# A change to a kernel

A Trainium2 kernel in Tile for eight cores. Each change is traced through the code before it is run; then its result is given, and at the end why.

## The inputs

From the reference program:

~~~python
kernel_name = 'mk_macaron_d2_jaxref_r8_ea7215'
~~~

The reference program's inputs, by name, type and shape, before any split over the cores:

~~~text
L0_attn_x: bfloat16 [8, 512, 128]
L0_attn_Wq: bfloat16 [128, 128]
L0_attn_Wk: bfloat16 [128, 128]
L0_attn_Wv: bfloat16 [128, 128]
L0_attn_Wo: bfloat16 [128, 128]
L0_attn_bo: bfloat16 [128]
L0_ffn_Wr: bfloat16 [128, 32]
L0_ffn_br: bfloat16 [32]
L0_ffn_Wg_s: bfloat16 [128, 64]
L0_ffn_bg_s: bfloat16 [64]
L0_ffn_Wu_s: bfloat16 [128, 64]
L0_ffn_bu_s: bfloat16 [64]
L0_ffn_Wd_s: bfloat16 [64, 128]
L0_ffn_bd_s: bfloat16 [128]
L0_ffn_Wg: bfloat16 [32, 128, 64]
L0_ffn_bg: bfloat16 [32, 64]
L0_ffn_Wu: bfloat16 [32, 128, 64]
L0_ffn_bu: bfloat16 [32, 64]
L0_ffn_Wd: bfloat16 [32, 64, 128]
L0_ffn_bd: bfloat16 [32, 128]
L1_attn_w_qkv: bfloat16 [128, 384]
L1_attn_w_out: bfloat16 [128, 128]
L1_attn_b_out: bfloat16 [128]
L1_attn_gamma: bfloat16 [128]
L1_attn_beta: bfloat16 [128]
L1_ffn_W1: bfloat16 [8, 128, 512]
L1_ffn_b1: bfloat16 [8, 512]
L1_ffn_W2: bfloat16 [8, 512, 128]
L1_ffn_b2: bfloat16 [8, 128]
L1_ffn_Wr: bfloat16 [128, 8]
L1_ffn_br: bfloat16 [8]
~~~

## The kernel

This version passes the check below.

~~~python
from contextlib import nullcontext
import concourse.bass as bass
from concourse import mybir
F32 = mybir.dt.float32
BF = mybir.dt.bfloat16
I32 = mybir.dt.int32
ACT = mybir.ActivationFunctionType
ALU = mybir.AluOpType
AX = mybir.AxisListType
NT = 4
T = 512
TH = 256
STAGES = 6
RS8 = 0.35355339059327373
SMAX = 64.0
LAG = 3
SPEC = 8
def input_shard_spec():
    return {"L0_attn_x": (("core_a", "core_b", "hbm"), None, None)}
def kernel(tc, ins, outs):
    nc = tc.nc
    out = outs[0]
    row = lambda ap: ap.rearrange("(o e) -> o e", o=1)
    with (
        tc.sbuf_pool(name="const", bufs=1) as cp,
        tc.sbuf_pool(name="work", bufs=2) as wp,
        tc.psum_pool(name="pbig", bufs=3) as pbig,
        tc.psum_pool(name="pacc", bufs=1) as pacc,
        tc.psum_pool(name="pmisc", bufs=1) as pmisc,
        tc.tile_pool(name="dram", bufs=2, space=bass.MemoryType.DRAM) as dp,
    ):
        xb = cp.tile([128, NT, 128], BF, name="xb")
        xsrc = ins["L0_attn_x"][0].rearrange("(t p) d -> p t d", p=128)
        nc.sync.dma_start(out=xb[:, 0:2, :], in_=xsrc[:, 0:2, :])
        nc.scalar.dma_start(out=xb[:, 2:4, :], in_=xsrc[:, 2:4, :])
        junk = cp.tile([1, 1], F32, name="junk")
        junk0 = cp.tile([1, 1], F32, name="junk0")
        onej = cp.tile([1, 1], F32, name="onej")
        nc.vector.memset(junk0[:], 0.0)
        nc.scalar.activation(out=junk[:], in_=junk0[:], func=ACT.Silu)
        wr = cp.tile([128, 32], BF, name="wr")
        br = cp.tile([1, 32], BF, name="br")
        wg = cp.tile([128, 33, 64], BF, name="wg")
        wu = cp.tile([128, 33, 64], BF, name="wu")
        wd = cp.tile([128, 17, 128], BF, name="wd")
        bd = cp.tile([33, 128], BF, name="bd")
        def ld0(q):
            nc.sync.dma_start(out=wg[:, 8 * q:8 * q + 8, :], in_=ins["L0_ffn_Wg"][8 * q:8 * q + 8].rearrange("e h i -> h e i"))
            nc.scalar.dma_start(out=wu[:, 8 * q:8 * q + 8, :], in_=ins["L0_ffn_Wu"][8 * q:8 * q + 8].rearrange("e h i -> h e i"))
        def ld0d(q):
            nc.sync.dma_start(out=wd[:, 4 * q:4 * q + 4, :], in_=ins["L0_ffn_Wd"][8 * q:8 * q + 8].rearrange("(p e) i d -> (e i) p d", e=2))
        nc.sync.dma_start(out=wr[:], in_=ins["L0_ffn_Wr"][:, :])
        nc.scalar.dma_start(out=br[:], in_=row(ins["L0_ffn_br"][:]))
        wgp = cp.tile([128, 33, 64], BF, name="wgp")
        wup = cp.tile([128, 33, 64], BF, name="wup")
        ld0(0)
        for i, (w, nme) in enumerate(((wgp, "bg"), (wup, "bu"))):
            (nc.sync, nc.scalar)[i].dma_start(out=w[127:128, 0:32, :], in_=ins["L0_ffn_" + nme].rearrange("(o e) i -> o e i", o=1))
            nc.sync.dma_start(out=w[127:128, 32, :], in_=row(ins["L0_ffn_" + nme + "_s"][:]))
        ld0(1)
        ld0d(0)
        ld0(2)
        ld0(3)
        ld0d(1)
        nc.sync.dma_start(out=bd[0:32, :], in_=ins["L0_ffn_bd"][:, :])
        nc.sync.dma_start(out=bd[32:33, :], in_=row(ins["L0_ffn_bd_s"][:]))
        nc.sync.dma_start(out=wg[:, 32, :], in_=ins["L0_ffn_Wg_s"][:, :])
        nc.sync.dma_start(out=wu[:, 32, :], in_=ins["L0_ffn_Wu_s"][:, :])
        ld0d(2)
        ld0d(3)
        nc.sync.dma_start(out=wd[0:64, 16, :], in_=ins["L0_ffn_Wd_s"][:, :])
        wqk_raw = cp.tile([128, 4, 128], BF, name="wqk_raw")
        for i, nme in enumerate(["Wq", "Wk", "Wv", "Wo"]):
            nc.sync.dma_start(out=wqk_raw[:, i, :], in_=ins["L0_attn_" + nme][:, :])
        wv0, wo0 = wqk_raw[:, 2, :], wqk_raw[:, 3, :]
        bo0 = cp.tile([1, 128], BF, name="bo0")
        nc.sync.dma_start(out=bo0[:], in_=row(ins["L0_attn_bo"][:]))
        w1 = cp.tile([128, 8, 512], BF, name="w1")
        w1r = cp.tile([128, 8, 512], BF, name="w1r")
        w1p = w1
        w2 = cp.tile([128, 8, 4, 128], BF, name="w2")
        wr1 = cp.tile([128, 8], BF, name="wr1")
        wr1r = cp.tile([128, 8], BF, name="wr1r")
        wr1p = cp.tile([128, 8], BF, name="wr1p")
        b2 = cp.tile([8, 128], BF, name="b2")
        wqkv1 = cp.tile([128, 384], BF, name="wqkv1")
        qkv4 = wqkv1.rearrange("p (g j c d) -> p g j c d", g=4, j=4, c=3)
        wv1 = cp.tile([128, 16, 8], BF, name="wv1")
        wo1 = cp.tile([128, 128], BF, name="wo1")
        bo1 = cp.tile([1, 128], BF, name="bo1")
        gam = cp.tile([128, 128], BF, name="gam")
        bet = cp.tile([128, 128], BF, name="bet")
        identf = cp.tile([128, 128], F32, name="identf")
        mk = cp.tile([128, 16, 8], BF, name="mk")
        zz = cp.tile([128, 128], BF, name="zz")
        wqp = cp.tile([128, 2, 4, 4, 32], BF, name="wqp")
        wqp1 = cp.tile([128, 2, 4, 4, 32], BF, name="wqp1")
        qkc = cp.tile([128, 3], F32, name="qkc")
        ti = cp.tile([128, 3, 4, 8], F32, name="ti")
        pts = [cp.tile([128, 4, 2, 16, 32], BF, name="pts%d" % i) for i in range(3)]
        sel8 = cp.tile([8, 8, 128], BF, name="sel8")
        ident = cp.tile([128, 128], BF, name="ident")
        lmat = cp.tile([128, 128], BF, name="lmat")
        e127 = cp.tile([1, 128], BF, name="e127")
        ones = cp.tile([128, 128], BF, name="ones")
        zer = cp.tile([1, 128], BF, name="zer")
        mhalf = cp.tile([128, 2, 1], F32, name="mhalf")
        nc.vector.memset(ones[:], 1.0)
        nc.gpsimd.affine_select(out=ident[:], in_=ones[:], pattern=[[-1, 128]], base=0, channel_multiplier=1,
                                compare_op=ALU.is_equal, fill=0.0)
        lsel = nc.gpsimd.affine_select(out=lmat[:], in_=ident[:], pattern=[[0, 128]], base=127, channel_multiplier=-1,
                                compare_op=ALU.is_gt, fill=-1.0)
        nc.vector.memset(lmat[:, 127:128], 0.0)
        nc.vector.memset(e127[:], 0.0)
        nc.vector.memset(e127[:, 127:128], 1.0)
        nc.vector.memset(mhalf[:], -0.5)
        nc.vector.memset(zer[:], 0.0)
        x = [cp.tile([128, 2, 128], F32, name="x%d" % h) for h in range(2)]
        xnf = [cp.tile([128, 2, 128], BF, name="xnf%d" % h) for h in range(2)]
        for h in range(2):
            nc.vector.memset(xnf[h][:, :, 127:128], 1.0)
        def w_tile(shape, dt, name, h, bufs=1):
            return wp.tile(shape, dt, tag="%s_%d" % (name, h), name="%s_%d" % (name, h), bufs=bufs)
        def urgent(f):
            def g(*args, **kw):
                with tc.high_priority():
                    return f(*args, **kw)
            return g
        pows = []
        wbs = []
        stts = []
        tps = []
        def stats(src, h):
            st = w_tile([128, 2, 6], F32, "st", h)
            mv = w_tile([128, 2, 2], F32, "mv", h)
            rs = w_tile([128, 2, 1], F32, "rs", h)
            for t in range(2):
                nc.vector.bn_stats(out=st[:, t, :], in_=src[:, t, :])
            for t in range(2):
                nc.vector.bn_aggr(out=mv[:, t, :], in_=st[:, t, :])
            nc.vector.tensor_scalar(out=rs[:], in0=mv[:, :, 1:2], scalar1=1e-5, scalar2=None, op0=ALU.add)
            pows.append(nc.gpsimd.tensor_tensor(out=rs[:], in0=rs[:], in1=mhalf[:], op=ALU.pow))
            return mv, rs
        @urgent
        def ln(src, w, h, perm=False):
            mv, rs = stats(src, h)
            xn = w_tile([128, 2, 128], BF, "xn", h) if w == 128 else xnf[h]
            tp = pmisc.tile([128, 2, 128], BF, tag="misc", name="tp")
            xT = w_tile([128, TH], BF, "xT", h)
            for t in range(2):
                nc.vector.tensor_scalar(out=xn[:, t, 0:w], in0=src[:, t, 0:w], scalar1=mv[:, t, 0:1], scalar2=rs[:, t, 0:1],
                                        op0=ALU.subtract, op1=ALU.mult)
                tps.append(nc.tensor.transpose(tp[:, t, :], xn[:, t, :], ident[:]))
            nc.scalar.copy(out=xT[:], in_=tp[:].rearrange("p t d -> p (t d)"))
            if not perm:
                return xn, xT
            xq = w_tile([128, TH], BF, "xq", h)
            nc.vector.tensor_copy(out=xq[:].rearrange("p (b a r) -> p b a r", b=4, a=4),
                                  in_=tp[:].rearrange("p t d -> p (t d)").rearrange("p (r a b) -> p b a r", a=4, b=4))
            return xn, xT, xq
        def zero_acc(ps, r):
            nc.tensor.matmul(ps, lhsT=zer[:], rhs=r, start=True, stop=False, skip_group_check=True)
        def mm(o, l, r):
            nc.tensor.matmul(o, lhsT=l, rhs=r, start=False, stop=False, skip_group_check=True)
        wrp = cp.tile([128, 2, 32], BF, name="wrp")
        def prep0(q):
            n = 8 if q < 4 else 1
            s = slice(8 * q, 8 * q + n)
            ps = pbig.tile([128, 2, 8, 64], F32, tag="big", name="pw")
            for i, w in enumerate((wg, wu)):
                nc.tensor.matmul(ps[:, i, 0:n].rearrange("p e i -> p (e i)"), lhsT=lmat[:], rhs=w[:, s, :].rearrange("p e i -> p (e i)"), start=True, stop=True)
            nc.scalar.copy(out=wgp[0:127, s, :], in_=ps[0:127, 0, 0:n])
            nc.scalar.copy(out=wup[0:127, s, :], in_=ps[0:127, 1, 0:n])
        def prepr():
            ps = pmisc.tile([128, 32], F32, tag="misc", name="pr")
            nc.tensor.matmul(ps[:], lhsT=lmat[:], rhs=wr[:], start=True, stop=False)
            nc.tensor.matmul(ps[:], lhsT=e127[:], rhs=br[:], start=False, stop=True)
            nc.vector.tensor_copy(out=wrp[:, 0, :], in_=ps[:])
            nc.vector.tensor_tensor(out=wrp[:, 1, :], in0=ps[:], in1=wrp[:, 0, :], op=ALU.subtract)
        @urgent
        def router0(xTs, h):
            n = len(xTs)
            tag = h if n == 1 else 2
            lg = pmisc.tile([128, 2 * n, 32], F32, tag="misc", name="lg")
            for t in range(2 * n):
                for i in range(2):
                    nc.tensor.matmul(lg[:, t, :], lhsT=xTs[t // 2][:, t % 2 * 128:(t % 2 + 1) * 128], rhs=wrp[:, i, :], start=i == 0, stop=i == 1)
            lgs = w_tile([128, 2 * n, 32], F32, "lgs", tag)
            aff = w_tile([128, 2 * n, 32], F32, "aff", tag)
            msk = w_tile([128, 2 * n, 32], F32, "msk", tag)
            m8 = w_tile([128, 2 * n, 8], F32, "m8", tag)
            ww = w_tile([128, 2 * n, 33], BF, "ww", tag)
            sm = w_tile([128, 2 * n, 1], F32, "sm", tag)
            nc.scalar.activation(out=aff[:], in_=lg[:], func=ACT.Tanh, scale=0.5)
            nc.vector.tensor_copy(out=lgs[:], in_=lg[:])
            for t in range(2 * n):
                nc.vector.max(out=m8[:, t, :], in_=lgs[:, t, :])
            nc.vector.tensor_tensor(out=msk[:], in0=lgs[:], in1=m8[:, :, 7:8].to_broadcast([128, 2 * n, 32]), op=ALU.is_ge)
            nc.vector.scalar_tensor_tensor(out=aff[:], in0=aff[:], scalar=1.0, in1=msk[:], op0=ALU.add, op1=ALU.mult)
            nc.vector.reduce_sum(out=sm[:], in_=aff[:], axis=AX.X)
            nc.vector.tensor_scalar(out=sm[:], in0=sm[:], scalar1=2e-9, scalar2=None, op0=ALU.add)
            nc.vector.reciprocal(out=sm[:], in_=sm[:])
            nc.vector.memset(ww[:, :, 32:33], 0.5)
            nc.vector.scalar_tensor_tensor(out=ww[:, :, 0:32], in0=aff[:], scalar=0.5, in1=sm[:].to_broadcast([128, 2 * n, 32]),
                                           op0=ALU.mult, op1=ALU.mult)
            wtp = pmisc.tile([33, 2 * n, 128], BF, tag="misc", name="wtp")
            for t in range(2 * n):
                nc.tensor.transpose(wtp[:, t, :], ww[:, t, :], ident[:])
            res = []
            for i in range(n):
                wT = w_tile([33, TH], BF, "wT", h + i)
                nc.vector.tensor_copy(out=wT[:], in_=wtp[:, 2 * i:2 * i + 2].rearrange("p t d -> p (t d)"))
                wsc = dp.tile([32, TH], BF, tag="wsc%d" % (h + i), name="wsc")
                nc.sync.dma_start(out=wsc[:], in_=wT[0:32, :])
                wb = w_tile([128, 16, TH], BF, "wb", h + i)
                for q in range(2):
                    for e in range(2):
                        wbs.append(nc.sync.dma_start(out=wb[64 * e:64 * e + 64, 8 * q:8 * q + 8, :],
                                                     in_=wsc[:].rearrange("(p e) (o t) -> e o p t", e=2, o=1)[e, :, 8 * q:8 * q + 8, :].to_broadcast([64, 8, TH])))
                res.append((xTs[i], wT, wb))
            return res
        def ffn0_pre(src, h):
            return router0([ln(src, 127, h)[1]], h)[0]
        def ffn0_main(src, h, pre, last, pool_q, pe_after=None, act_after=None):
            xT, wT, wb = pre
            acc = pacc.tile([128, 2, 128], F32, tag="acc", name="acc")
            hs = [None] * 9
            def up(q):
                P, n = (128, 2) if q < 8 else (64, 1)
                gu = pbig.tile([128, 2, 2, TH], F32, tag="big", name="gu")
                with (tc.issue_after(pe_after) if pe_after is not None else nullcontext()):
                    for i, w in enumerate((wgp, wup)):
                        for j in range(n):
                            l = w[:, 4 * q + 2 * j:4 * q + 2 * j + 2, :].rearrange("p a b -> p (a b)") if q < 8 else w[:, 32, :]
                            nc.tensor.matmul(gu[0:P, i, j, :], lhsT=l, rhs=xT[:], start=True, stop=True)
                s = wp.tile([128, 2, TH], BF, tag="s", name="s", bufs=3)
                hh = wp.tile([128, 2, TH], BF, tag="h", name="h", bufs=12)
                with (tc.issue_after(act_after) if act_after is not None else nullcontext()):
                    nc.scalar.activation(out=s[0:P, 0:n], in_=gu[0:P, 0, 0:n], func=ACT.Silu)
                nc.vector.tensor_tensor(out=hh[0:P, 0:n], in0=gu[0:P, 1, 0:n], in1=s[0:P, 0:n], op=ALU.mult)
                hs[q] = hh
                last["s"] = s
            def down(q):
                P, n = (128, 2) if q < 8 else (64, 1)
                hh = hs[q]
                h2 = wp.tile([128, 2, TH], BF, tag="h2", name="h2", bufs=5)
                if q < 8:
                    eng = nc.gpsimd if q in pool_q else nc.vector
                    r = eng.tensor_tensor(out=h2[:], in0=wb[:, 2 * q:2 * q + 2, :], in1=hh[:], op=ALU.mult)
                    if eng is nc.gpsimd:
                        last["pool"] = r
                else:
                    nc.vector.tensor_scalar(out=h2[0:P, 0], in0=hh[0:P, 0], scalar1=0.5, scalar2=None, op0=ALU.mult)
                for j in range(n):
                    for t in range(2):
                        mm(acc[:, t, :], h2[0:P, j, t * 128:(t + 1) * 128], wd[0:P, 2 * q + j, :])
            order = [0, 1, 2, 3, 4, 5, 6, 8, 7]
            for i in range(9 + LAG):
                if i < 9:
                    up(order[i])
                if i == LAG - 1:
                    zero_acc(acc[:].rearrange("p t d -> p (t d)"), xT[0:1, :])
                    for t in range(2):
                        mm(acc[:, t, :], wT[:, t * 128:(t + 1) * 128], bd[:])
                if i >= LAG:
                    down(order[i - LAG])
                yield
            with tc.high_priority():
                nc.vector.tensor_tensor(out=x[h][:], in0=acc[:], in1=src, op=ALU.add)
        def vtok(V, xT, wv, h):
            ps = pmisc.tile([128, 2, 128], F32, tag="misc", name="vps")
            for t in range(2):
                nc.tensor.matmul(ps[:, t, :], lhsT=xT[:, t * 128:(t + 1) * 128], rhs=wv, start=True, stop=True)
            nc.vector.tensor_copy(out=V[:, 2 * h:2 * h + 2, :, 0:8], in_=ps[:].rearrange("p t (h d) -> p t h d", h=16))
        def proj(oT, wo, bo):
            ps = pmisc.tile([128, 2, 128], F32, tag="misc", name="ops")
            for t in range(2):
                nc.tensor.matmul(ps[:, t, :], lhsT=oT[:, t * 128:(t + 1) * 128], rhs=wo, start=True, stop=False)
                nc.tensor.matmul(ps[:, t, :], lhsT=ones[0:1, :], rhs=bo[:], start=False, stop=True)
            return ps
        qT0 = cp.tile([128, 4, T], BF, name="qT0")
        kT0 = cp.tile([128, 4, T], BF, name="kT0")
        qv = qT0[:].rearrange("p g (x r) -> p g x r", r=32)
        V0 = cp.tile([128, NT, 16, 9], BF, name="V0")
        V1 = cp.tile([128, NT, 16, 9], BF, name="V1")
        sq = cp.tile([128, 2, 2, 128], F32, name="sq")
        n2 = cp.tile([128, 2, NT, 16], F32, name="n2")
        def attn0_pre(h):
            xn, xT, xq = ln(x[h], 128, h, perm=True)
            yield
            for gp in range(2):
                if gp:
                    yield
                ps = pbig.tile([128, 2, 2, TH], F32, tag="big", name="qk")
                for i, rhs in enumerate((xq, xT)):
                    for j in range(2):
                        nc.tensor.matmul(ps[:, i, j, :], lhsT=wqp[:, i, 2 * gp + j].rearrange("p a b -> p (a b)"), rhs=rhs[:], start=True, stop=True)
                hi = wp.tile([128, 2, 2, TH], BF, tag="hi", name="hi", bufs=2)
                for i in range(2):
                    nc.scalar.activation(out=hi[:, i], in_=ps[:, i], func=ACT.Identity, bias=qkc[:, 0:1])
                nc.vector.scalar_tensor_tensor(out=qv[:, 2 * gp:2 * gp + 2, :, 16 * h:16 * h + 16], in0=hi[:, 0].rearrange("p j (x r) -> p j x r", r=16),
                                               scalar=qkc[:, 1:2], in1=ps[:, 0].rearrange("p j (x r) -> p j x r", r=16), op0=ALU.mult, op1=ALU.add)
                stts.append(nc.vector.scalar_tensor_tensor(out=kT0[:, 2 * gp:2 * gp + 2, TH * h:TH * h + TH], in0=hi[:, 1], scalar=qkc[:, 2:3], in1=ps[:, 1],
                                               op0=ALU.mult, op1=ALU.add))
            yield
            with tc.issue_after(stts[-1].ins):
                vtok(V0, xT, wv0, h)
            with tc.high_priority():
                qk = pmisc.tile([128, 2, 2, 128], F32, tag="misc", name="qkt")
                for i in range(2):
                    for t in range(2):
                        nc.tensor.matmul(qk[:, i, t, :], lhsT=xT[:, t * 128:(t + 1) * 128], rhs=wqk_raw[:, i, :], start=True, stop=True)
                nc.scalar.activation(out=sq[:], in_=qk[:], func=ACT.Square)
                nc.vector.reduce_sum(out=n2[:, :, 2 * h:2 * h + 2, :], in_=sq[:].rearrange("p i t (h d) -> p i t h d", d=8), axis=AX.X)
        @urgent
        def attn0_flag():
            n3 = cp.tile([128, 2, 16], F32, name="n3")
            n4 = cp.tile([16, 2], F32, name="n4")
            n5 = cp.tile([16, 1], BF, name="n5")
            fli = cp.tile([1, 1], I32, name="fli")
            nc.vector.reduce_max(out=n3[:], in_=n2[:].rearrange("p i t h -> p i h t"), axis=AX.X)
            ntp = pmisc.tile([16, 2, 128], F32, tag="misc", name="ntp")
            for i in range(2):
                nc.tensor.transpose(ntp[:, i, :], n3[:, i, :], identf[:])
            nc.vector.reduce_max(out=n4[:], in_=ntp[:], axis=AX.X)
            nc.vector.tensor_tensor(out=n4[:, 0:1], in0=n4[:, 0:1], in1=n4[:, 1:2], op=ALU.mult)
            nc.vector.tensor_scalar(out=n5[:], in0=n4[:, 0:1], scalar1=8.0 * SMAX * SMAX, scalar2=None, op0=ALU.is_le)
            fl = pmisc.tile([1, 1], F32, tag="misc", name="fl")
            nc.tensor.matmul(fl[:], lhsT=n5[:], rhs=ones[0:16, 0:1], start=True, stop=True)
            nc.vector.tensor_copy(out=fli[:], in_=fl[:])
            return nc.values_load(fli[0:1, 0:1], min_val=0, max_val=16)
        units = [(hp, k) for hp in range(8) for k in range(4)]
        exps = []
        def score0(i):
            hp, k = units[i]
            pt = pts[hp % 3]
            sc = pbig.tile([128, 2, 16, 32], F32, tag="big", name="st")
            for u in range(2):
                h = 2 * hp + u
                g, j = h // 4, h % 4
                m = nc.tensor.matmul(sc[:, u, :, 8 * k:32], lhsT=kT0[32 * j:32 * j + 25, g, k * 128:(k + 1) * 128],
                                     rhs=qv[32 * j:32 * j + 25, g, :, 8 * k:32], start=True, stop=True, tile_position=(32 * j, 0))
            a = nc.scalar.activation(out=pt[:, k, :, :, 8 * k:32], in_=sc[:, :, :, 8 * k:32], func=ACT.Exp, scale=RS8)
            dg = pt[:, k, :, :, 8 * k:8 * k + 8]
            nc.gpsimd.affine_select(out=dg, in_=dg, pattern=[[0, 2], [1, 4], [4, 4], [16, 8]], base=0,
                                    channel_multiplier=-1, compare_op=ALU.is_ge, fill=0.0)
            return m, a
        def softmax_fallback(safe):
            with tc.If(safe != 16):
                qn = cp.tile([128, NT, 128], BF, name="qn")
                kg = cp.tile([128, T], BF, name="kg")
                mp = cp.tile([128, NT, 4, 32], BF, name="mp")
                nc.vector.memset(mp[:], 0.0)
                with tc.For_i(0, 4, 1) as g:
                    qg = qT0[:, bass.ds(g, 1), :].rearrange("p o (x t r) -> p (o t) x r", t=4, r=8)
                    nc.vector.tensor_copy(out=qn[:].rearrange("p t (x r) -> p t x r", r=8), in_=qg)
                    nc.vector.tensor_copy(out=kg[:], in_=kT0[:, bass.ds(g, 1), :].rearrange("p o t -> p (o t)"))
                    for t in range(NT):
                        n = (t + 1) * 128
                        for jp in range(2):
                            sc = pbig.tile([128, 2, T], F32, tag="big", name="sc")
                            for u in range(2):
                                j = 2 * jp + u
                                nc.tensor.matmul(sc[:, u, 0:n], lhsT=qn[32 * j:32 * j + 24, t, :],
                                                 rhs=kg[32 * j:32 * j + 24, 0:n], start=True, stop=False, tile_position=(32 * j, 0))
                                nc.tensor.matmul(sc[:, u, n - 128:n], lhsT=mk[:].rearrange("p x r -> p (x r)"), rhs=ident[:], start=False, stop=True)
                            nc.vector.tensor_reduce(out=mp[:, t, 2 * jp:2 * jp + 2, 24:25], in_=sc[:, :, 0:n], axis=AX.X, op=ALU.max, negate=True)
                    mt = pmisc.tile([128, NT, 128], BF, tag="misc", name="mt")
                    for t in range(NT):
                        nc.tensor.transpose(mt[:, t, :], mp[:, t].rearrange("p a b -> p (a b)"), ident[:])
                    nc.vector.tensor_tensor(out=qg, in0=mt[:].rearrange("p t (x r) -> p t x r", r=8), in1=qg, op=ALU.add)
                for i in range(SPEC):
                    score0(i)
        accs0 = [None, None]
        def pv0(i):
            hp, k = units[i]
            pt = pts[hp % 3]
            f = hp // 4
            if i % 16 == 0:
                accs0[f] = pacc.tile([128, 4, 8, 9], F32, tag="acc", name="pv0")
                zero_acc(accs0[f][:].rearrange("p a b c -> p (a b c)"), pt[0:1, 0].rearrange("p u x r -> p (u x r)")[:, 0:288])
            for u in range(2):
                for b in range(4):
                    mm(accs0[f][:, b, 2 * (hp % 4) + u, :], pt[:, k, u, 4 * b:4 * b + 4, :].rearrange("p a r -> p (a r)"), V0[:, k, 2 * hp + u, :])
        @urgent
        def attn0_tail(f):
            o = w_tile([128, 8, 4, 8], BF, "o", f)
            rc = w_tile([128, 4, 8, 1], F32, "rc", f)
            nc.vector.reciprocal(out=rc[:], in_=accs0[f][:, :, :, 8:9])
            nc.vector.tensor_tensor(out=o[:].rearrange("p h b d -> p b h d"), in0=accs0[f][:, :, :, 0:8],
                                    in1=rc[:].to_broadcast([128, 4, 8, 8]), op=ALU.mult)
            oT = w_tile([128, TH], BF, "oT", f)
            nc.vector.transpose(out=oT[:], in_=o[:].rearrange("p h b d -> p (h b d)"))
            ps = proj(oT, wo0, bo0)
            nc.vector.tensor_tensor(out=x[f][:], in0=ps[:], in1=x[f][:], op=ALU.add)
        @urgent
        def ffn1_pre(h):
            xn, xT = ln(x[h], 127, h)
            lg = pmisc.tile([128, 2, 8], F32, tag="misc", name="lg1")
            for t in range(2):
                nc.tensor.matmul(lg[:, t, :], lhsT=xT[:, t * 128:(t + 1) * 128], rhs=wr1p[:], start=True, stop=True)
            ls = w_tile([128, 2, 8], F32, "ls", h)
            m8 = w_tile([128, 2, 8], F32, "m81", h)
            mk8 = w_tile([128, 2, 8], F32, "mk8", h)
            mn8 = w_tile([128, 2, 8], F32, "mn8", h)
            mx = w_tile([128, 2, 1], F32, "mx", h)
            sm = w_tile([128, 2, 1], F32, "sm1", h)
            rr = w_tile([128, 2, 8], BF, "rr", h)
            nc.vector.tensor_copy(out=ls[:], in_=lg[:])
            for t in range(2):
                nc.vector.max(out=m8[:, t, :], in_=ls[:, t, :])
            nc.vector.tensor_tensor(out=mk8[:], in0=ls[:], in1=m8[:, :, 1:2].to_broadcast([128, 2, 8]), op=ALU.is_ge)
            nc.vector.tensor_tensor(out=mk8[:], in0=mk8[:], in1=ls[:], op=ALU.mult)
            nc.vector.reduce_max(out=mx[:], in_=mk8[:], axis=AX.X)
            nc.vector.tensor_tensor(out=mk8[:], in0=mk8[:], in1=mx[:].to_broadcast([128, 2, 8]), op=ALU.subtract)
            nc.scalar.activation(out=mk8[:], in_=mk8[:], func=ACT.Tanh, scale=0.5)
            nc.vector.tensor_scalar(out=mn8[:], in0=mk8[:], scalar1=-1.0, scalar2=1.0, op0=ALU.mult, op1=ALU.add)
            nc.vector.reciprocal(out=mn8[:], in_=mn8[:])
            nc.vector.scalar_tensor_tensor(out=mk8[:], in0=mk8[:], scalar=1.0, in1=mn8[:], op0=ALU.add, op1=ALU.mult)
            nc.vector.reduce_sum(out=sm[:], in_=mk8[:], axis=AX.X)
            nc.vector.reciprocal(out=sm[:], in_=sm[:])
            nc.vector.scalar_tensor_tensor(out=rr[:], in0=mk8[:], scalar=0.5, in1=sm[:].to_broadcast([128, 2, 8]), op0=ALU.mult, op1=ALU.mult)
            rtp = pmisc.tile([8, 2, 128], BF, tag="misc", name="rtp")
            for t in range(2):
                nc.tensor.transpose(rtp[:, t, :], rr[:, t, :], ident[:])
            rT = w_tile([8, TH], BF, "rT", h)
            nc.vector.tensor_copy(out=rT[:], in_=rtp[:].rearrange("p t d -> p (t d)"))
            xss = []
            for ep in range(4):
                rb = pmisc.tile([128, 2, TH], F32, tag="misc", name="rb")
                for u in range(2):
                    nc.tensor.matmul(rb[:, u, :], lhsT=sel8[:, 2 * ep + u, :], rhs=rT[:], start=True, stop=True)
                xs = w_tile([128, 2, TH], BF, "xs", h, bufs=4)
                nc.vector.tensor_tensor(out=xs[:], in0=rb[:], in1=xT[:].rearrange("p (o t) -> p o t", o=1).to_broadcast([128, 2, TH]), op=ALU.mult)
                xss.append(xs)
            return xT, rT, xss
        def ffn1_main(h, pre):
            xT, rT, xss = pre
            acc = pacc.tile([128, 2, 128], F32, tag="acc", name="acc1")
            hh = [None] * 8
            def up(e):
                ph = pbig.tile([128, 4, TH], F32, tag="big", name="ph")
                hh[e] = wp.tile([128, 4, TH], BF, tag="hs", name="hs", bufs=4)
                for c in range(4):
                    nc.tensor.matmul(ph[:, c, :], lhsT=w1p[:, e, c * 128:(c + 1) * 128], rhs=xss[e // 2][:, e % 2, :], start=True, stop=True)
                nc.scalar.activation(out=hh[e][:], in_=ph[:], func=ACT.Relu)
            def down(e):
                for c in range(4):
                    for t in range(2):
                        mm(acc[:, t, :], hh[e][:, c, t * 128:(t + 1) * 128], w2[:, e, c, :])
            for e in range(9):
                if e < 8:
                    up(e)
                if e == 0:
                    zero_acc(acc[:].rearrange("p t d -> p (t d)"), xT[0:1, :])
                    for t in range(2):
                        mm(acc[:, t, :], rT[:, t * 128:(t + 1) * 128], b2[:])
                if e >= 1:
                    down(e - 1)
                yield
            with tc.high_priority():
                nc.vector.tensor_tensor(out=x[h][:], in0=acc[:], in1=x[h][:], op=ALU.add)
        qT1 = cp.tile([128, 4, T], BF, name="qT1")
        kT1 = cp.tile([128, 4, T], BF, name="kT1")
        xns = [None, None]
        def attn1_pre(h):
            xn, xT = ln(x[h], 128, h)
            xns[h] = xn
            yield
            for gp in range(2):
                if gp:
                    yield
                ps = pbig.tile([128, 2, 2, TH], F32, tag="big", name="qk1")
                for i in range(2):
                    for j in range(2):
                        nc.tensor.matmul(ps[:, i, j, :], lhsT=wqp1[:, i, 2 * gp + j].rearrange("p a b -> p (a b)"), rhs=xT[:], start=True, stop=True)
                nc.scalar.activation(out=qT1[:, 2 * gp:2 * gp + 2, TH * h:TH * h + TH], in_=ps[:, 0], func=ACT.Copy, scale=RS8)
                nc.vector.tensor_copy(out=kT1[:, 2 * gp:2 * gp + 2, TH * h:TH * h + TH], in_=ps[:, 1])
            yield
            vtok(V1, xT, wv1[:].rearrange("p h d -> p (h d)"), h)
        accs1 = [None, None]
        pt1 = {}
        def score1(u):
            hq, kp, hp = u
            sc = pbig.tile([128, 2, 2, TH], F32, tag="big", name="st1")
            pt1[u] = wp.tile([128, 2, 2, TH], BF, tag="pt", name="pt1", bufs=6)
            for kk in range(2):
                k = 2 * kp + kk
                for w in range(2):
                    g, j = hp // 2, 2 * (hp % 2) + w
                    nc.tensor.matmul(sc[:, w, kk, :], lhsT=kT1[32 * j:32 * j + 8, g, k * 128:(k + 1) * 128],
                                     rhs=qT1[32 * j:32 * j + 8, g, TH * hq:TH * hq + TH], start=True, stop=True, tile_position=(32 * j, 0))
            if hp % 3 == 1:
                for w in range(2):
                    nc.vector.tensor_scalar(out=pt1[u][:, w], in0=sc[:, w], scalar1=0.0, scalar2=None, op0=ALU.max)
            else:
                nc.scalar.activation(out=pt1[u][:], in_=sc[:], func=ACT.Relu)
        def pv1(u):
            hq, kp, hp = u
            if (kp, hp) == (0, 0):
                accs1[hq] = pacc.tile([128, 2, 16, 9], F32, tag="acc", name="pv1")
                zero_acc(accs1[hq][:].rearrange("p a b c -> p (a b c)"), pt1[u][0:1].rearrange("p a b c -> p (a b c)")[:, 0:288])
            for w in range(2):
                for kk in range(2):
                    for t in range(2):
                        mm(accs1[hq][:, t, 2 * hp + w, :], pt1[u][:, w, kk, t * 128:(t + 1) * 128], V1[:, 2 * kp + kk, 2 * hp + w, :])
        def attn1_main(hq):
            us = [(hq, kp, hp) for kp in range(2) for hp in range(8)]
            L = 2
            for i in range(16 + L):
                if i < 16:
                    score1(us[i])
                if i >= L:
                    pv1(us[i - L])
                yield
        @urgent
        def attn1_tail(h, xn):
            acc = accs1[h]
            o = w_tile([128, 2, 16, 8], BF, "o1", h)
            rc = w_tile([128, 2, 16, 1], F32, "rc1", h)
            nc.vector.tensor_scalar(out=rc[:], in0=acc[:, :, :, 8:9], scalar1=1e-6, scalar2=None, op0=ALU.add)
            nc.vector.reciprocal(out=rc[:], in_=rc[:])
            nc.vector.tensor_tensor(out=o[:], in0=acc[:, :, :, 0:8], in1=rc[:].to_broadcast([128, 2, 16, 8]), op=ALU.mult)
            tp = pmisc.tile([128, 2, 128], BF, tag="misc", name="tp2")
            for t in range(2):
                nc.tensor.transpose(tp[:, t, :], o[:, t].rearrange("p h d -> p (h d)"), ident[:])
            oT = w_tile([128, TH], BF, "oT", h)
            nc.scalar.copy(out=oT[:], in_=tp[:].rearrange("p t d -> p (t d)"))
            ps = proj(oT, wo1[:], bo1)
            y = w_tile([128, 2, 128], F32, "y", h)
            nc.vector.tensor_tensor(out=y[:], in0=ps[:], in1=xn[:], op=ALU.add)
            xb2 = w_tile([128, 2, 128], F32, "xb2", h)
            for t in range(2):
                nc.gpsimd.tensor_tensor(out=xb2[:, t, :], in0=x[h][:, t, :], in1=bet[:], op=ALU.add)
            mv, rs = stats(y, h)
            yb = w_tile([128, 2, 128], BF, "yb", h)
            yc = w_tile([128, 2, 128], BF, "yc", h)
            for t in range(2):
                nc.vector.tensor_scalar(out=yb[:, t, :], in0=y[:, t, :], scalar1=mv[:, t, 0:1], scalar2=rs[:, t, 0:1],
                                        op0=ALU.subtract, op1=ALU.mult)
            nc.vector.tensor_tensor(out=yc[:], in0=yb[:], in1=gam[:].rearrange("p (o d) -> p o d", o=1).to_broadcast([128, 2, 128]), op=ALU.mult)
            nc.vector.tensor_tensor(out=x[h][:], in0=xb2[:], in1=yc[:], op=ALU.add)
        def run(main, bg=None, start=0):
            for i, _ in enumerate(main):
                if bg is not None and i >= start:
                    next(bg, None)
            if bg is not None:
                for _ in bg:
                    pass
        def preps():
            for q in range(1, 4):
                prep0(q)
                yield
                if q == 3:
                    prep0(4)
                yield
        with tc.issue_after(lsel.ins):
            xTs = [ln(xb[:, 2 * h:2 * h + 2, :], 127, h)[1] for h in range(2)]
        with tc.issue_after(tps[-1].ins):
            prepr()
            prep0(0)
        pre = router0(xTs, 0)
        with tc.issue_after(pows[1].ins):
            for i, r in enumerate((24, 16, 8)):
                nc.gpsimd.memset(ti[:, i], 1.0 if i == 0 else -1.0)
                nc.gpsimd.affine_select(out=ti[:, i], in_=ti[:, i], pattern=[[-32, 4], [-1, 8]], base=-r, channel_multiplier=1,
                                        compare_op=ALU.is_equal, fill=0.0)
            nc.gpsimd.memset(ti[:, 0, :, 1:8], 0.0)
            for i in range(3):
                for k in range(1, 4):
                    nc.gpsimd.memset(pts[i][:, k, :, :, 0:8 * k], 0.0)
            nc.gpsimd.memset(wqp[:], 0.0)
            for i in range(2):
                for c in range(3):
                    nc.gpsimd.tensor_copy(out=wqp[:, i, :, :, 8 * c:8 * c + 8], in_=wqk_raw[:, i, :].rearrange("p (g j d) -> p g j d", g=4, j=4))
            nc.gpsimd.memset(V0[:, :, :, 8:9], 1.0)
        nc.vector.reduce_sum(out=qkc[:], in_=ti[:].rearrange("p i j d -> p i (j d)"), axis=AX.X)
        nc.vector.tensor_tensor(out=qkc[:, 2:3], in0=qkc[:, 2:3], in1=qkc[:, 0:1], op=ALU.add)
        last = {}
        run(ffn0_main(xb[:, 0:2, :], 0, pre[0], last, (0, 3, 5)), preps(), 0)
        with tc.issue_after(wbs[-1].ins):
            for q in range(4):
                s = slice(2 * q, 2 * q + 2)
                nc.sync.dma_start(out=w1[0:127, s, :], in_=ins["L1_ffn_W1"][s, 0:127, :].rearrange("e d h -> d e h"))
                nc.sync.dma_start(out=w1r[:, s, :], in_=ins["L1_ffn_W1"][s, 127:128, :].rearrange("e o h -> o e h").to_broadcast([128, 2, 512]))
            for e in range(8):
                nc.sync.dma_start(out=w2[:, e], in_=ins["L1_ffn_W2"][e].rearrange("(c p) d -> p c d", p=128))
            nc.sync.dma_start(out=w1p[127:128], in_=ins["L1_ffn_b1"].rearrange("(o e) h -> o e h", o=1))
            nc.sync.dma_start(out=wr1[:], in_=ins["L1_ffn_Wr"][:, :])
            nc.sync.dma_start(out=wr1r[:], in_=ins["L1_ffn_Wr"][127:128, :].to_broadcast([128, 8]))
            nc.sync.dma_start(out=wr1p[127:128], in_=row(ins["L1_ffn_br"][:]))
            nc.sync.dma_start(out=b2[:], in_=ins["L1_ffn_b2"][:, :])
            nc.sync.dma_start(out=wqkv1[:], in_=ins["L1_attn_w_qkv"][:, :])
            nc.sync.dma_start(out=wo1[:], in_=ins["L1_attn_w_out"][:, :])
            nc.sync.dma_start(out=bo1[:], in_=row(ins["L1_attn_b_out"][:]))
            nc.sync.dma_start(out=gam[:], in_=row(ins["L1_attn_gamma"][:]).to_broadcast([128, 128]))
            nc.sync.dma_start(out=bet[:], in_=row(ins["L1_attn_beta"][:]).to_broadcast([128, 128]))
        if STAGES >= 2:
            run(ffn0_main(xb[:, 2:4, :], 1, pre[1], last, (0,)), attn0_pre(0), 8)
        else:
            run(ffn0_main(xb[:, 2:4, :], 1, pre[1], last, (0,)))
        with tc.issue_after(last["pool"].ins):
            nc.gpsimd.tensor_copy(out=identf[:], in_=ident[:])
            nc.gpsimd.memset(zz[:], 0.0)
            nc.gpsimd.affine_select(out=mk[:].rearrange("p x r -> p (x r)"), in_=zz[:], pattern=[[1, 4], [4, 4], [16, 8]], base=0,
                                    channel_multiplier=-1, compare_op=ALU.is_ge, fill=-1.0e6)
            nc.gpsimd.memset(V1[:, :, :, 8:9], 1.0)
            nc.gpsimd.memset(sel8[:], 1.0)
            nc.gpsimd.affine_select(out=sel8[:], in_=sel8[:], pattern=[[-1, 8], [0, 128]], base=0,
                                    channel_multiplier=1, compare_op=ALU.is_equal, fill=0.0)
            nc.gpsimd.memset(wqp1[:], 0.0)
        if STAGES >= 2:
            nc.scalar.activation(out=junk[:], in_=last["s"][0:1, 0, 0:1], func=ACT.Exp)
            run(attn0_pre(1))
            for i in range(SPEC):
                score0(i)
            safe = attn0_flag()
            softmax_fallback(safe)
            exp0 = nc.vector.tensor_copy(out=onej[:], in_=kT0[0:1, 3, T - 1:T])
            with tc.issue_after(exp0.ins):
                for e in range(8):
                    nc.vector.tensor_tensor(out=w1p[0:127, e], in0=w1[0:127, e], in1=w1r[0:127, e], op=ALU.subtract)
                nc.vector.tensor_tensor(out=wr1p[0:127], in0=wr1[0:127], in1=wr1r[0:127], op=ALU.subtract)
                for i in range(2):
                    nc.vector.tensor_copy(out=wqp1[:, i, :, :, 0:8], in_=qkv4[:, :, :, i, :])
                nc.vector.tensor_copy(out=wv1[:], in_=wqkv1.rearrange("p (h c d) -> p h c d", h=16, c=3)[:, :, 2, :])
            L = 4
            done = 0
            for i in range(SPEC, 32 + L):
                if i < 32:
                    m, a = score0(i)
                for _ in range(2):
                    if done <= i - L:
                        pv0(done)
                        done += 1
                        if done in (16, 32):
                            f = done // 16 - 1
                            attn0_tail(f)
                            if STAGES >= 3:
                                pre[f] = ffn0_pre(x[f][:], f)
        if STAGES >= 3:
            pe_a, act_a = m.ins, a.ins
            with tc.issue_after(act_a):
                nc.scalar.activation(out=junk[:], in_=junk0[:], func=ACT.Silu)
            run(ffn0_main(x[0][:], 0, pre[0], last, (0, 2, 4, 6), pe_a, act_a))
            if STAGES >= 4:
                pre1 = [ffn1_pre(0), None]
            run(ffn0_main(x[1][:], 1, pre[1], last, (0, 2, 4, 6), pe_a, act_a))
        if STAGES >= 4:
            pre1[1] = ffn1_pre(1)
            run(ffn1_main(0, pre1[0]))
            if STAGES >= 5:
                run(ffn1_main(1, pre1[1]), attn1_pre(0), 7)
                run(attn1_main(0), attn1_pre(1), 5)
                attn1_tail(0, xns[0])
                if STAGES >= 6:
                    pre1[0] = ffn1_pre(0)
                run(attn1_main(1))
                attn1_tail(1, xns[1])
                if STAGES >= 6:
                    pre1[1] = ffn1_pre(1)
            else:
                run(ffn1_main(1, pre1[1]))
        for h in range(2):
            if STAGES >= 6:
                run(ffn1_main(h, pre1[h]))
            mine = cp.tile([128, TH], BF, name="mine%d" % h)
            evh = cp.tile([128, 8, TH], BF, name="every%d" % h)
            nc.vector.tensor_copy(out=mine[:], in_=x[h][:].rearrange("p t d -> p (t d)"))
            with tc.collective(replica_groups=[list(range(8))], shared_outs=[evh[:]], sems=1) as cc:
                (recv,) = cc.sems
                cc.remote_dma_broadcast_einops(evh[:], mine[:], remote_sem=recv, repeat="R p f -> S p R f")
                cc.wait_inc(recv, 16, acquire=[evh[:]])
            for t in range(2):
                (nc.sync, nc.scalar)[t].dma_start(out=out[:, TH * h + 128 * t:TH * h + 128 * t + 128, :].rearrange("r p d -> p r d"),
                                                  in_=evh[:, :, 128 * t:128 * t + 128])
~~~

## The check

Each version is built for the chip and then run in the instruction-level simulator with its race detector on. The run must end, and the outputs must be finite and agree with the reference within bounds. A version can fail by a data race, a semaphore race, a deadlock, NaN or inf, wrong values, a read of memory that it has not written, or a refusal by the build. The simulator fills memory that was never written with NaN and refuses most reads of bytes that still belong to an earlier tile. Tile gives a tile its slot at its first write; tiles of one tag take their slots in the order in which the code first writes them, while other ready work may be reordered; a deadlock over slots is found when the kernel is built. The race detector takes semaphore waits and drains, with what follows from them, as order. Queue order serves between TensorE's matmuls and transposes, except in the row-tile case below; on another engine it does not order a compute instruction's write after an earlier compute instruction's read, whatever the distance. It also counts as data races, when nothing orders them, two engines on one PSUM bank and 32-partition quadrant, reads included; two matmuls from different row tiles of one tiling mode into one bank and quadrant; and two Pool instructions in which different Q7 cores both read or both write the same 16 partitions, the cores being counted from each operand's start partition. A wait on an engine's compute instruction covers its earlier compute instructions. Most reads of SBUF or PSUM bytes last written under another tensor's name are refused, padding included.

## Change 1, to the kernel above

~~~diff
--- before.py
+++ after.py
@@ -193,16 +193,17 @@
             sm = w_tile([128, 2 * n, 1], F32, "sm", tag)
             nc.scalar.activation(out=aff[:], in_=lg[:], func=ACT.Tanh, scale=0.5)
             nc.vector.tensor_copy(out=lgs[:], in_=lg[:])
+            nc.scalar.add(out=aff[:], in_=aff[:], add=1.0)
             for t in range(2 * n):
                 nc.vector.max(out=m8[:, t, :], in_=lgs[:, t, :])
-            nc.vector.tensor_tensor(out=msk[:], in0=lgs[:], in1=m8[:, :, 7:8].to_broadcast([128, 2 * n, 32]), op=ALU.is_ge)
-            nc.vector.scalar_tensor_tensor(out=aff[:], in0=aff[:], scalar=1.0, in1=msk[:], op0=ALU.add, op1=ALU.mult)
-            nc.vector.reduce_sum(out=sm[:], in_=aff[:], axis=AX.X)
+            for t in range(2 * n):
+                nc.vector.scalar_tensor_tensor(out=msk[:, t, :], in0=lgs[:, t, :], scalar=m8[:, t, 7:8], in1=aff[:, t, :], op0=ALU.is_ge, op1=ALU.mult,
+                                               accum_out=sm[:, t, :])
             nc.vector.tensor_scalar(out=sm[:], in0=sm[:], scalar1=2e-9, scalar2=None, op0=ALU.add)
             nc.vector.reciprocal(out=sm[:], in_=sm[:])
             nc.vector.memset(ww[:, :, 32:33], 0.5)
-            nc.vector.scalar_tensor_tensor(out=ww[:, :, 0:32], in0=aff[:], scalar=0.5, in1=sm[:].to_broadcast([128, 2 * n, 32]),
-                                           op0=ALU.mult, op1=ALU.mult)
+            for t in range(2 * n):
+                nc.vector.tensor_scalar(out=ww[:, t, 0:32], in0=msk[:, t, :], scalar1=sm[:, t, :], scalar2=0.5, op0=ALU.mult, op1=ALU.mult)
             wtp = pmisc.tile([33, 2 * n, 128], BF, tag="misc", name="wtp")
             for t in range(2 * n):
                 nc.tensor.transpose(wtp[:, t, :], ww[:, t, :], ident[:])
@@ -409,17 +410,19 @@
             nc.vector.tensor_copy(out=ls[:], in_=lg[:])
             for t in range(2):
                 nc.vector.max(out=m8[:, t, :], in_=ls[:, t, :])
-            nc.vector.tensor_tensor(out=mk8[:], in0=ls[:], in1=m8[:, :, 1:2].to_broadcast([128, 2, 8]), op=ALU.is_ge)
-            nc.vector.tensor_tensor(out=mk8[:], in0=mk8[:], in1=ls[:], op=ALU.mult)
-            nc.vector.reduce_max(out=mx[:], in_=mk8[:], axis=AX.X)
+            for t in range(2):
+                nc.vector.scalar_tensor_tensor(out=mk8[:, t, :], in0=ls[:, t, :], scalar=m8[:, t, 1:2], in1=ls[:, t, :], op0=ALU.is_ge, op1=ALU.mult)
+            nc.vector.tensor_scalar(out=mx[:], in0=m8[:, :, 0:1], scalar1=0.0, scalar2=None, op0=ALU.max)
             nc.vector.tensor_tensor(out=mk8[:], in0=mk8[:], in1=mx[:].to_broadcast([128, 2, 8]), op=ALU.subtract)
             nc.scalar.activation(out=mk8[:], in_=mk8[:], func=ACT.Tanh, scale=0.5)
             nc.vector.tensor_scalar(out=mn8[:], in0=mk8[:], scalar1=-1.0, scalar2=1.0, op0=ALU.mult, op1=ALU.add)
             nc.vector.reciprocal(out=mn8[:], in_=mn8[:])
-            nc.vector.scalar_tensor_tensor(out=mk8[:], in0=mk8[:], scalar=1.0, in1=mn8[:], op0=ALU.add, op1=ALU.mult)
-            nc.vector.reduce_sum(out=sm[:], in_=mk8[:], axis=AX.X)
+            for t in range(2):
+                nc.vector.scalar_tensor_tensor(out=mk8[:, t, :], in0=mk8[:, t, :], scalar=1.0, in1=mn8[:, t, :], op0=ALU.add, op1=ALU.mult,
+                                               accum_out=sm[:, t, :])
             nc.vector.reciprocal(out=sm[:], in_=sm[:])
-            nc.vector.scalar_tensor_tensor(out=rr[:], in0=mk8[:], scalar=0.5, in1=sm[:].to_broadcast([128, 2, 8]), op0=ALU.mult, op1=ALU.mult)
+            for t in range(2):
+                nc.vector.tensor_scalar(out=rr[:, t, :], in0=mk8[:, t, :], scalar1=sm[:, t, :], scalar2=0.5, op0=ALU.mult, op1=ALU.mult)
             rtp = pmisc.tile([8, 2, 128], BF, tag="misc", name="rtp")
             for t in range(2):
                 nc.tensor.transpose(rtp[:, t, :], rr[:, t, :], ident[:])
@@ -480,21 +483,24 @@
             vtok(V1, xT, wv1[:].rearrange("p h d -> p (h d)"), h)
         accs1 = [None, None]
         pt1 = {}
-        def score1(u):
-            hq, kp, hp = u
-            sc = pbig.tile([128, 2, 2, TH], F32, tag="big", name="st1")
-            pt1[u] = wp.tile([128, 2, 2, TH], BF, tag="pt", name="pt1", bufs=6)
+        def score1(us):
+            scs = []
+            for u in us:
+                scs.append(pbig.tile([128, 2, 2, TH], F32, tag="big", name="st1"))
+                pt1[u] = wp.tile([128, 2, 2, TH], BF, tag="pt", name="pt1", bufs=6)
             for kk in range(2):
-                k = 2 * kp + kk
-                for w in range(2):
-                    g, j = hp // 2, 2 * (hp % 2) + w
-                    nc.tensor.matmul(sc[:, w, kk, :], lhsT=kT1[32 * j:32 * j + 8, g, k * 128:(k + 1) * 128],
-                                     rhs=qT1[32 * j:32 * j + 8, g, TH * hq:TH * hq + TH], start=True, stop=True, tile_position=(32 * j, 0))
-            if hp % 3 == 1:
-                for w in range(2):
-                    nc.vector.tensor_scalar(out=pt1[u][:, w], in0=sc[:, w], scalar1=0.0, scalar2=None, op0=ALU.max)
-            else:
-                nc.scalar.activation(out=pt1[u][:], in_=sc[:], func=ACT.Relu)
+                for (hq, kp, hp), sc in zip(us, scs):
+                    k = 2 * kp + kk
+                    for w in range(2):
+                        g, j = hp // 2, 2 * (hp % 2) + w
+                        nc.tensor.matmul(sc[:, w, kk, :], lhsT=kT1[32 * j:32 * j + 8, g, k * 128:(k + 1) * 128],
+                                         rhs=qT1[32 * j:32 * j + 8, g, TH * hq:TH * hq + TH], start=True, stop=True, tile_position=(32 * j, 0))
+            for u, sc in zip(us, scs):
+                if u[2] % 8 in (1, 4, 7):
+                    for w in range(2):
+                        nc.vector.tensor_scalar(out=pt1[u][:, w], in0=sc[:, w], scalar1=0.0, scalar2=None, op0=ALU.max)
+                else:
+                    nc.scalar.activation(out=pt1[u][:], in_=sc[:], func=ACT.Relu)
         def pv1(u):
             hq, kp, hp = u
             if (kp, hp) == (0, 0):
@@ -506,12 +512,12 @@
                         mm(accs1[hq][:, t, 2 * hp + w, :], pt1[u][:, w, kk, t * 128:(t + 1) * 128], V1[:, 2 * kp + kk, 2 * hp + w, :])
         def attn1_main(hq):
             us = [(hq, kp, hp) for kp in range(2) for hp in range(8)]
-            L = 2
-            for i in range(16 + L):
-                if i < 16:
-                    score1(us[i])
-                if i >= L:
-                    pv1(us[i - L])
+            for i in range(9):
+                if i < 8:
+                    score1(us[2 * i:2 * i + 2])
+                if i >= 1:
+                    for u in us[2 * i - 2:2 * i]:
+                        pv1(u)
                 yield
         @urgent
         def attn1_tail(h, xn):
@@ -533,13 +539,11 @@
             for t in range(2):
                 nc.gpsimd.tensor_tensor(out=xb2[:, t, :], in0=x[h][:, t, :], in1=bet[:], op=ALU.add)
             mv, rs = stats(y, h)
-            yb = w_tile([128, 2, 128], BF, "yb", h)
-            yc = w_tile([128, 2, 128], BF, "yc", h)
-            for t in range(2):
-                nc.vector.tensor_scalar(out=yb[:, t, :], in0=y[:, t, :], scalar1=mv[:, t, 0:1], scalar2=rs[:, t, 0:1],
-                                        op0=ALU.subtract, op1=ALU.mult)
-            nc.vector.tensor_tensor(out=yc[:], in0=yb[:], in1=gam[:].rearrange("p (o d) -> p o d", o=1).to_broadcast([128, 2, 128]), op=ALU.mult)
-            nc.vector.tensor_tensor(out=x[h][:], in0=xb2[:], in1=yc[:], op=ALU.add)
+            yg = w_tile([128, 2, 128], F32, "yg", h)
+            for t in range(2):
+                nc.vector.scalar_tensor_tensor(out=yg[:, t, :], in0=y[:, t, :], scalar=mv[:, t, 0:1], in1=gam[:], op0=ALU.subtract, op1=ALU.mult)
+            for t in range(2):
+                nc.vector.scalar_tensor_tensor(out=x[h][:, t, :], in0=yg[:, t, :], scalar=rs[:, t, 0:1], in1=xb2[:, t, :], op0=ALU.mult, op1=ALU.add)
         def run(main, bg=None, start=0):
             for i, _ in enumerate(main):
                 if bg is not None and i >= start:
@@ -642,7 +646,7 @@
             pe_a, act_a = m.ins, a.ins
             with tc.issue_after(act_a):
                 nc.scalar.activation(out=junk[:], in_=junk0[:], func=ACT.Silu)
-            run(ffn0_main(x[0][:], 0, pre[0], last, (0, 2, 4, 6), pe_a, act_a))
+            run(ffn0_main(x[0][:], 0, pre[0], last, (0, 1, 2, 4, 5, 6), pe_a, act_a))
             if STAGES >= 4:
                 pre1 = [ffn1_pre(0), None]
             run(ffn0_main(x[1][:], 1, pre[1], last, (0, 2, 4, 6), pe_a, act_a))
@@ -651,7 +655,7 @@
             run(ffn1_main(0, pre1[0]))
             if STAGES >= 5:
                 run(ffn1_main(1, pre1[1]), attn1_pre(0), 7)
-                run(attn1_main(0), attn1_pre(1), 5)
+                run(attn1_main(0), attn1_pre(1), 1)
                 attn1_tail(0, xns[0])
                 if STAGES >= 6:
                     pre1[0] = ffn1_pre(0)
~~~

### Trace

1. The hunks in order.
 - `router0`: ACT adds 1.0 to `aff`. Per-`t` `scalar_tensor_tensor` writes `msk` with `accum_out=sm[:, t, :]`. `ww` comes from per-`t` `tensor_scalar`. All tiles are SBUF.
 - `ffn1_pre`: per-`t` masked `mk8`, `mx` from `m8[:, :, 0:1]`, `sm` by `accum_out`, `rr` by `tensor_scalar`.
 - `score1`: takes a pair and interleaves its matmuls by `kk`. Tags `big` (3 slots) and `pt` (6).
 - `attn1_main`: 9 trips, pairs, lag of one pair.
 - `attn1_tail`: `yb`, `yc` replaced by F32 `yg`.
 - `ffn0_main(x[0])` in the second FFN phase: pool set (0, 1, 2, 4, 5, 6).
 - `attn1_pre(1)` starts at trip 1 instead of 5.

2. `router0` values. The old code formed (aff+1)*mask and then summed. The new code does `nc.scalar.add(out=aff[:], in_=aff[:], add=1.0)`, an in-place ACT operation after the Tanh on the same tile. The Trainium skill lists adding a constant among what ScalarE does. Tile tracks the read after write on `aff` and the later DVE reads. Then (lgs >= m8[7])*aff goes to `msk`, all 32 columns of each `t`, so no byte of `msk` is unwritten when `ww` reads it. The values are equal to the old ones.

3. Does `accum_out` read an `sm` that nothing wrote? `sm` has shape [128, 2n, 1], and each `t` gives [128, 1] in F32. The old `reduce_sum` into `sm` is gone, so `accum_out` is the only first writer. The Trainium skill's Vector engine page describes an accumulator output as a second instruction with no inputs, whose output is where the accumulator goes. That is a write, not an addition onto old bytes. All 2n columns are written before the `tensor_scalar` adding 2e-9 reads `sm[:]`. The reduction is taken as a sum; the printed lines do not show its definition. That remains a small doubt, together with the builder's acceptance of the argument on this instruction.

4. `ww[:, t, 0:32]` = msk*sm*0.5. The pointer scalar is F32 [128, 1] and the second scalar is an immediate, the same mix of operand kinds the engine accepts. Column 32 is still set by the memset to 0.5, so all 33 columns are present for the transpose.

5. `ffn1_pre`, `mx`. The old value was the maximum of mask*ls over 8 columns. Two columns hold the selected logits, the others hold 0, so it is max(top1, 0). The new line takes `m8[:, :, 0:1]`, the largest of the eight, and maxes it with 0.0. With top1 = -0.3, both give 0; with 1.2, both give 1.2. A tie at the second value leaves the maximum unchanged. Equal.

6. `mk8` in `ffn1_pre`. The first STT reads `ls` twice and writes `mk8`. The later one has `out=mk8[:, t, :]` and `in0=mk8[:, t, :]`, the same address per element, as the unsplit instruction had. `sm` receives the sum of (mk8+1)*mn8 per `t`. `rr` = mk8*sm*0.5, as before. All operands start at partition 0, so the quadrant hazard between two SBUF inputs does not arise.

7. `score1` banks. `sc` is [128, 2, 2, 256] F32, 4096 bytes, so `w` steps one 2 KiB bank. For pair (hp 0, 1), j is 0, 1 for the first tile and 2, 3 for the second. Row tile 0 writes bank A0, 1 writes A1, 2 writes B0, 3 writes B1. Does the `kk` interleave put two row tiles into one bank? At kk=1 each row tile returns to its own bank, at columns 256 to 511. No bank mixes row tiles within a tile's life. When a slot passes to another tile, the new matmul waits for the release, which depends on the reader, which waited for the old matmuls. This closes the bank conflict. Each output is a lone start/stop matmul, so the cleared bits over a bank lose no partial sum.

8. Do 3 `big` slots suffice for pairs? Trip 0 takes slots 0 and 1. Trip 1 takes slot 2, and its second tile waits for an earlier tile to be evacuated. The Relu of trip 0 depends only on matmuls issued earlier. After trip 2 a `qk1` tile joins the rotation, its evacuation independent of later tiles. No circular wait forms. PSUM remains 6+1+1 = 8 banks.

9. `pt` slots. Trip i writes tiles 2i and 2i+1. Trip 3 writes 6 and 7, needing the slots of 0 and 1, read by `pv1` in trip 1, earlier on PE. Trip 7 writes 14 and 15, needing 8 and 9, read in trip 5. Trip 8 only drains pair 7. `zero_acc` runs at (0, 0) in trip 1 ahead of all `mm` into that accumulator.

10. Does `start=1` still give `kT1` and `V1` in time? `run` advances the background after each body. After trip 1: ln; trip 2: gp 0; trip 3: gp 1; trip 4: `vtok`. Trip 4 scores us[8], us[9], kp=1, reading `kT1` columns 256 to 511, which gp 0 and gp 1 had already written in trace order. Trip 5 runs `pv1` of us[8], reading `V1` tokens 2 and 3, written by `vtok` after trip 4. Had the start remained 5, trip 4 would read unwritten columns; 1 is the value that fits nine trips.

11. `attn1_pre(1)` begins sooner, but `x[1]` was finished by `ffn1_main(1)` and all uses of the older `xT_1` precede it. `xns[1]` is set well before `attn1_tail(1)`.

12. `attn1_tail`: (y-mean)*gam*rs+xb2 is algebraically the old result, with F32 intermediates. `x[h]` is rewritten after the Pool reads for `xb2`; the write reads `xb2`, so that order is in the data. `yg` takes 2048 bytes for both halves, the same as the removed `yb` plus `yc`.

13. Pool set. `h2`, `wb`, `hh` are SBUF bf16, legal for GpSimd, all from partition 0, so the same cores own the same partitions. `hh` has 12 slots for 9 tiles; `h2` slots are freed by PE matmuls in code order. `last["pool"]` is read only before this call.

14. The places traced close. The riskiest access is the read of `kT1` columns 256 to 511 at trip 4, closed by `run(attn1_main(0), attn1_pre(1), 1)` placing gp 1 after trip 3. The remaining doubt is the builder's treatment of `accum_out` and `nc.scalar.add`. The forecast is a pass.

Verdict before the run: it passes the check (chance of passing: 82 in 100).

### Result

The version passed the check.

## Why change 1 passed

A near version read memory that it had not written, or went out of bounds:

~~~text
concourse.bass_interp.WorkerFailure: Worker process crashed during simulation: 1 (exit code 1), 2 (exit code 1), 3 (exit code 1), 4 (exit code 1), 5 (exit code 1), 6 (exit code 1), 7 (exit code 1), 8 (exit code 1)
Worker 1 raised RuntimeError: Attempt to read data for sbuf tensor V1_207 (id: 58) accessed memory that's partially uninitialized
(The other workers' errors are in this exception's `raised`, and on stderr.)
~~~

From that version to this one:

~~~diff
--- before.py
+++ after.py
@@ -656,5 +656,5 @@
             if STAGES >= 5:
                 run(ffn1_main(1, pre1[1]), attn1_pre(0), 7)
-                run(attn1_main(0), attn1_pre(1), 2)
+                run(attn1_main(0), attn1_pre(1), 1)
                 attn1_tail(0, xns[0])
                 if STAGES >= 6:
~~~

The tightest place is V1's second half. `attn1_pre` yields after `ln`, after each `gp`, and ends with `vtok(V1, ...)`, so `vtok` is the fourth `next`. In `attn1_main` the pairs give 9 trips: trip 4 scores us[8] and us[9] (kp=1), and trip 5 runs their `pv1`, which reads `V1[:, 2 * kp + kk, ...]`, token tiles 2 and 3.

With `run(attn1_main(0), attn1_pre(1), 1)` the four parts follow trips 1, 2, 3 and 4. `vtok` is therefore traced right before trip 5, with no trip to spare. Tile derives the order from the accesses as they are traced, so the matmul waits for that write.

The near version's start of 2 puts `vtok` after trip 5, behind its first reader. Only column 8 of those token tiles was then written, by `nc.gpsimd.memset(V1[:, :, :, 8:9], 1.0)`. That fits the message, which names V1 as "partially uninitialized"; the exact matmul, likely the one of us[8], is not named. kT1 would still have been in time: with start 2, gp 0 follows trip 3 and trip 4 needs only g=0. The deciding rule, that memory never written must as a rule not be read, comes from the check; the trip counts come from the code.

The trace in hindsight. Step 10 decided it: its four background parts after trips 1 to 4, and `vtok` ahead of trip 5's `pv1`, are recounted and right. Its "1 is the value that fits nine trips" says too much: by the same count a start of 0 would trace `vtok` after trip 3, also in time, so 1 is the latest start that fits.

Step 14 is false in "The riskiest access is the read of `kT1` columns 256 to 511 at trip 4, closed by ... placing gp 1 after trip 3". Trip 4 scores hp 0 and 1, so g=0, which gp 0 writes after trip 2, a trip early. gp 1 is first needed at trip 6, by hp 4 and 5. The access without slack is V1 at trip 5.

Step 3 left open the sum meaning and acceptance of `accum_out`, and step 14 `nc.scalar.add`; the pass settles both for the build and simulator, and no chip run is shown.

To carry over. When a loop is regrouped into fewer trips beside a background generator, count after which trip each generator part is traced and compare it with the first trip that reads its output, for every buffer it writes; here V1 was tighter than kT1.
